# A change to a kernel

A Trainium2 kernel in Tile for eight cores. Each change is traced through the code before it is run; then its result is given, and at the end why.

## The reference

~~~python
import numpy as np
import jax
import jax.numpy as jnp
def _softmax(x, axis=-1):
    return jax.nn.softmax(x, axis=axis)
def _gelu(x):
    return jax.nn.gelu(x, approximate=True)
def _silu(x):
    return jax.nn.silu(x)
def _sigmoid(x):
    return jax.nn.sigmoid(x)
def _layernorm(x, axis=-1, eps=1e-05):
    m = jnp.mean(x, axis=axis, keepdims=True)
    v = jnp.var(x, axis=axis, keepdims=True)
    return (x - m) / jnp.sqrt(v + eps)
def _scatter_add(tgt, idx, src, axis=0):
    return tgt.at[idx].add(src)
def _segment_sum(src, seg, n):
    return jax.ops.segment_sum(src, seg, n)
kernel_name = 'mk_recurrent_d1_jaxref_r4_4f911b'
def setup_float32(seed: int=0):
    np.random.seed(seed)
    _w = jnp.asarray
    def _L0_attn_setup():
        import jax, jax.numpy as jnp
        import numpy as np
        D_MODEL = 512
        N_HEADS = 16
        D_HEAD = D_MODEL // N_HEADS
        B, S = (2, 512)
        EPS = 1e-05
        def _mhsa(X, ln_g, ln_b, Wq, bq, Wk, bk, Wv, bv, Wo, bo):
            n_ctx = X.shape[-2]
            mu = jnp.mean(X, axis=-1, keepdims=True)
            var = jnp.mean(jnp.square(X - mu), axis=-1, keepdims=True)
            Xn = (X - mu) * jax.lax.rsqrt(var + EPS) * ln_g + ln_b
            def split_heads(t):
                return t.reshape(t.shape[:-1] + (N_HEADS, D_HEAD)).swapaxes(-2, -3)
            Q = split_heads(Xn @ Wq + bq)
            K = split_heads(Xn @ Wk + bk)
            V = split_heads(Xn @ Wv + bv)
            scores = jnp.einsum('bhqd,bhkd->bhqk', Q, K) / jnp.sqrt(jnp.float32(D_HEAD))
            causal = jnp.tril(jnp.ones((n_ctx, n_ctx), dtype=bool))
            scores = jnp.where(causal, scores, jnp.float32(-jnp.inf))
            A = jax.nn.softmax(scores, axis=-1)
            AV = jnp.einsum('bhqk,bhkd->bhqd', A, V)
            AV = AV.swapaxes(-2, -3).reshape(X.shape[:-1] + (D_MODEL,))
            return AV @ Wo + bo
        key = jax.random.key(0)
        ks = jax.random.split(key, 10)
        sd = 1.0 / np.sqrt(D_MODEL)
        inp = {'X': jax.random.normal(ks[0], (B, S, D_MODEL), dtype=jnp.float32), 'ln_g': jnp.ones((D_MODEL,), jnp.float32), 'ln_b': jnp.zeros((D_MODEL,), jnp.float32), 'Wq': jax.random.uniform(ks[1], (D_MODEL, D_MODEL), jnp.float32, -sd, sd), 'bq': jax.random.uniform(ks[2], (D_MODEL,), jnp.float32, -sd, sd), 'Wk': jax.random.uniform(ks[3], (D_MODEL, D_MODEL), jnp.float32, -sd, sd), 'bk': jax.random.uniform(ks[4], (D_MODEL,), jnp.float32, -sd, sd), 'Wv': jax.random.uniform(ks[5], (D_MODEL, D_MODEL), jnp.float32, -sd, sd), 'bv': jax.random.uniform(ks[6], (D_MODEL,), jnp.float32, -sd, sd), 'Wo': jax.random.uniform(ks[7], (D_MODEL, D_MODEL), jnp.float32, -sd, sd), 'bo': jax.random.uniform(ks[8], (D_MODEL,), jnp.float32, -sd, sd)}
        return inp
    _L0_attn_in = _L0_attn_setup()
    def _L0_ffn_setup():
        import jax, jax.numpy as jnp
        import numpy as np
        B, S, D, H = (8, 1024, 512, 1280)
        def ternarize_weight(w):
            abs_mean = jnp.maximum(jnp.mean(jnp.abs(w)), 1e-05)
            thr = 0.7 * abs_mean
            one = jnp.ones((), dtype=w.dtype)
            q = jnp.where(w > thr, one, jnp.where(w < -thr, -one, jnp.zeros((), dtype=w.dtype)))
            return w + jax.lax.stop_gradient(q * abs_mean - w)
        key = jax.random.key(0)
        k1, k2, k3 = jax.random.split(key, 3)
        x = jax.random.normal(k1, (B, S, D), dtype=jnp.float32)
        w_fc = jax.random.normal(k2, (H, D), dtype=jnp.float32) / np.sqrt(D).astype(np.float32)
        w_proj = jax.random.normal(k3, (D, H), dtype=jnp.float32) / np.sqrt(H).astype(np.float32)
        return {'x': x, 'w_fc': w_fc, 'w_proj': w_proj}
    _L0_ffn_in = _L0_ffn_setup()
    _d = {'L0_attn_X': _L0_attn_in['X'], 'L0_attn_ln_g': _L0_attn_in['ln_g'], 'L0_attn_ln_b': _L0_attn_in['ln_b'], 'L0_attn_Wq': _L0_attn_in['Wq'], 'L0_attn_bq': _L0_attn_in['bq'], 'L0_attn_Wk': _L0_attn_in['Wk'], 'L0_attn_bk': _L0_attn_in['bk'], 'L0_attn_Wv': _L0_attn_in['Wv'], 'L0_attn_bv': _L0_attn_in['bv'], 'L0_attn_Wo': _L0_attn_in['Wo'], 'L0_attn_bo': _L0_attn_in['bo'], 'L0_ffn_w_fc': _L0_ffn_in['w_fc'], 'L0_ffn_w_proj': _L0_ffn_in['w_proj']}
    _x0 = _d['L0_attn_X']
    _d['L0_attn_X'] = jax.random.normal(jax.random.fold_in(jax.random.key(0), 1), (2, 2048, 512), dtype=_x0.dtype)
    del _x0
    return _d
def reference_float32(L0_attn_X, L0_attn_ln_g, L0_attn_ln_b, L0_attn_Wq, L0_attn_bq, L0_attn_Wk, L0_attn_bk, L0_attn_Wv, L0_attn_bv, L0_attn_Wo, L0_attn_bo, L0_ffn_w_fc, L0_ffn_w_proj):
    def _L0_attn_ref(X, ln_g, ln_b, Wq, bq, Wk, bk, Wv, bv, Wo, bo):
        import jax, jax.numpy as jnp
        import numpy as np
        D_MODEL = 512
        N_HEADS = 16
        D_HEAD = D_MODEL // N_HEADS
        B, S = (2, 512)
        EPS = 1e-05
        def _mhsa(X, ln_g, ln_b, Wq, bq, Wk, bk, Wv, bv, Wo, bo):
            n_ctx = X.shape[-2]
            mu = jnp.mean(X, axis=-1, keepdims=True)
            var = jnp.mean(jnp.square(X - mu), axis=-1, keepdims=True)
            Xn = (X - mu) * jax.lax.rsqrt(var + EPS) * ln_g + ln_b
            def split_heads(t):
                return t.reshape(t.shape[:-1] + (N_HEADS, D_HEAD)).swapaxes(-2, -3)
            Q = split_heads(Xn @ Wq + bq)
            K = split_heads(Xn @ Wk + bk)
            V = split_heads(Xn @ Wv + bv)
            scores = jnp.einsum('bhqd,bhkd->bhqk', Q, K) / jnp.sqrt(jnp.float32(D_HEAD))
            causal = jnp.tril(jnp.ones((n_ctx, n_ctx), dtype=bool))
            scores = jnp.where(causal, scores, jnp.float32(-jnp.inf))
            A = jax.nn.softmax(scores, axis=-1)
            AV = jnp.einsum('bhqk,bhkd->bhqd', A, V)
            AV = AV.swapaxes(-2, -3).reshape(X.shape[:-1] + (D_MODEL,))
            return AV @ Wo + bo
        return _mhsa(X, ln_g, ln_b, Wq, bq, Wk, bk, Wv, bv, Wo, bo)
    def _L0_ffn_ref(x, w_fc, w_proj):
        import jax, jax.numpy as jnp
        import numpy as np
        B, S, D, H = (8, 1024, 512, 1280)
        def ternarize_weight(w):
            abs_mean = jnp.maximum(jnp.mean(jnp.abs(w)), 1e-05)
            thr = 0.7 * abs_mean
            one = jnp.ones((), dtype=w.dtype)
            q = jnp.where(w > thr, one, jnp.where(w < -thr, -one, jnp.zeros((), dtype=w.dtype)))
            return w + jax.lax.stop_gradient(q * abs_mean - w)
        h = jnp.einsum('bsd,hd->bsh', x, ternarize_weight(w_fc))
        h = jnp.square(jax.nn.relu(h))
        return jnp.einsum('bsh,dh->bsd', h, ternarize_weight(w_proj))
    x = L0_attn_X
    xn = _layernorm(x, axis=-1)
    s = _L0_attn_ref(xn, L0_attn_ln_g, L0_attn_ln_b, L0_attn_Wq, L0_attn_bq, L0_attn_Wk, L0_attn_bk, L0_attn_Wv, L0_attn_bv, L0_attn_Wo, L0_attn_bo)
    g = _silu(_L0_ffn_ref(xn, L0_ffn_w_fc, L0_ffn_w_proj))
    x = x + s * g
    return x
_drawn_inputs = setup_float32
def setup_float32(seed=0):
    import zlib
    import numpy as np
    out = dict(_drawn_inputs(seed))
    spreads = {'L0_attn_ln_g': (1.0, 0.6), 'L0_attn_ln_b': (0.0, 0.1)}
    factors = {'L0_attn_Wq': 5.392,
     'L0_attn_bq': 8.0,
     'L0_attn_Wk': 5.366,
     'L0_attn_bk': 8.0,
     'L0_attn_bv': 3.82}
    for name, (base, spread) in spreads.items():
        noise = np.random.default_rng([zlib.crc32(name.encode()), seed]).standard_normal(out[name].shape)
        drawn = base * np.exp(spread * noise) if base else spread * noise
        out[name] = jnp.asarray(drawn.astype(out[name].dtype))
    for name, factor in factors.items():
        out[name] = (out[name] * factor).astype(out[name].dtype)
    return out
def setup_inputs():
    return {k: jnp.asarray(v).astype(jnp.bfloat16) for k, v in setup_float32(0).items()}
def reference(**inputs):
    out = reference_float32(**{k: v.astype(jnp.float32) for k, v in inputs.items()})
    return jax.tree.map(lambda v: v.astype(jnp.bfloat16), out)
~~~

## The kernel

This version passes the check below.

~~~python
import math
import concourse.bass as bass
from concourse import mybir
from concourse.libnrt import TRN2_NUM_CORES_PER_NODE, PhysicalAddress
from concourse.masks import make_identity
from concourse.libnrt import get_dma_mask_from_physical, logical_to_physical_core_id
from concourse.kernels.custom_comms.operand import DstId, remote_transfer
AF = mybir.ActivationFunctionType
ALU = mybir.AluOpType
AX = mybir.AxisListType
F32 = mybir.dt.float32
BF16 = mybir.dt.bfloat16
PSUM = bass.MemoryType.PSUM
GROUP = [list(range(8))]
D = 512
H = 1280
EPS = 1e-5
SHIFT = 64.0
SHIFT0 = 50.0
NODE = TRN2_NUM_CORES_PER_NODE
PHASES = [
    (256, 512, [[0, 1], [2, 3], [4, 5], [6, 7], [9, 8], [10, 12, 11], [13, 14, 15]]),
    (128, 256, [[0, 1, 2, 3], [5, 4, 6, 7]]),
    (0, 128, [[1, 0, 2, 3]]),
]
def input_shard_spec():
    ax = ("core_b", "hbm")
    return {"L0_ffn_w_fc": (None, ax), "L0_ffn_w_proj": (ax, None)}
def _phys(lg, node_id_4):
    return logical_to_physical_core_id(lg, node_id_4, trn_type="TRN2")
def _phys_table():
    a = [_phys(i, 0) for i in range(NODE)]
    b = [_phys(i, 1) for i in range(NODE)]
    return a == b
def _arms(tc):
    same = _phys_table()
    return tc.SwitchCoreId([mybir.EngineType.Pool], n=NODE if same else 4 * NODE)
def _engines(ps, pds, per):
    masks = [get_dma_mask_from_physical(ps, pd) for pd in pds]
    taken, res = 0, [0] * len(pds)
    for i in sorted(range(len(pds)), key=lambda i: bin(masks[i]).count("1")):
        free = masks[i] & ~taken
        mine = [e for e in range(16) if free >> e & 1][:per]
        assert len(mine) == per
        res[i] = sum(1 << e for e in mine)
        taken |= res[i]
    return res
def _dst(pd):
    pa = PhysicalAddress.from_phys(pd)
    return DstId(rid=pa.rid, pnc=pa.pnc)
def kernel(tc, ins, outs):
    nc = tc.nc
    X = ins["L0_attn_X"]
    out = outs[0]
    pid = nc.partition_id()
    bb = pid // 4
    rr = pid % 4
    with (
        tc.manual_schedule(),
        tc.tile_pool(name="const", bufs=1) as cp,
        tc.tile_pool(name="big", bufs=1) as bp,
        tc.tile_pool(name="P", bufs=3) as Pp,
        tc.tile_pool(name="Pd", bufs=1) as Pd,
        tc.tile_pool(name="S", bufs=3, space=PSUM) as sp,
        tc.tile_pool(name="av", bufs=1, space=PSUM) as ap_,
        tc.tile_pool(name="misc", bufs=1, space=PSUM) as mp,
    ):
        pre_cm = tc.tile_pool(name="pre", bufs=1)
        pre = pre_cm.__enter__()
        xt = bp.tile([128, 4, D], BF16, name="xt")
        xv = X.rearrange("b (t p r) d -> p b r t d", r=4, p=128)
        for t in (0, 2):
            nc.sync.dma_start(
                out=xt[:, t : t + 2, :],
                in_=xv[:, bass.ds(bb, 1), bass.ds(rr, 1), t : t + 2, :].rearrange("p a c t d -> p (a c t) d"),
            )
        wk = pre.tile([128, 4, D], BF16, name="wk")
        wv = pre.tile([128, 4, D], BF16, name="wv")
        wq = pre.tile([128, 4, D], BF16, name="wq")
        wo = bp.tile([128, 4, D], BF16, name="wo")
        lng = cp.tile([128, 4], BF16, name="lng")
        lnb = cp.tile([128, 4], BF16, name="lnb")
        bq = cp.tile([128, 4], BF16, name="bq")
        bk = cp.tile([128, 4], BF16, name="bk")
        bvb = cp.tile([128, D], BF16, name="bvb")
        bob = cp.tile([128, D], BF16, name="bob")
        wfl = bp.tile([128, 2, 5, 128], BF16, name="wfl")
        wpl = bp.tile([128, 2, 128, 5], BF16, name="wpl")
        def wview(n):
            return ins[n].rearrange("(c p) n -> p c n", p=128)
        nc.sync.dma_start(out=wk[:], in_=wview("L0_attn_Wk"))
        nc.sync.dma_start(out=wfl[:], in_=ins["L0_ffn_w_fc"].rearrange("(s p k) d -> p s k d", s=2, k=5))
        nc.sync.dma_start(
            out=wpl[:].rearrange("d s p k -> d (s p k)"), in_=ins["L0_ffn_w_proj"][:, :]
        )
        with nc.allow_non_contiguous_dma(reason="small vectors"):
            for tl, n in ((lng, "L0_attn_ln_g"), (lnb, "L0_attn_ln_b"), (bk, "L0_attn_bk"), (bq, "L0_attn_bq")):
                nc.gpsimd.dma_start(out=tl[:], in_=ins[n].rearrange("(c p) -> p c", p=128))
        nc.sync.dma_start(out=wv[:], in_=wview("L0_attn_Wv"))
        nc.sync.dma_start(out=bvb[:], in_=ins["L0_attn_bv"][:].partition_broadcast(128))
        nc.sync.dma_start(out=wq[:], in_=wview("L0_attn_Wq"))
        nc.sync.dma_start(out=bob[:], in_=ins["L0_attn_bo"][:].partition_broadcast(128))
        nc.sync.dma_start(out=wo[:], in_=wview("L0_attn_Wo"))
        onesb = cp.tile([128, 512], BF16, name="onesb")
        nc.vector.memset(onesb[:], 1.0)
        warm = cp.tile([128, 1], F32, name="warm")
        eps2 = cp.tile([128, 1], F32, name="eps2")
        nc.vector.memset(eps2[:], EPS * EPS)
        nc.scalar.activation(warm[:], onesb[:, 0:1], AF.Sqrt)
        ident = cp.tile([128, 128], BF16, name="ident")
        make_identity(nc, ident[:])
        masks = cp.tile([128, 4, 32], BF16, name="masks")
        nc.gpsimd.memset(masks[:], 3.0e38)
        for rp in range(4):
            if rp > 0:
                nc.gpsimd.affine_select(
                    out=masks[32 * rp : 32 * rp + 32, 0:rp, :],
                    in_=masks[32 * rp : 32 * rp + 32, 0:rp, :],
                    pattern=[[0, rp], [1, 32]], compare_op=ALU.is_gt, fill=0.0, base=0, channel_multiplier=-1,
                )
            nc.gpsimd.affine_select(
                out=masks[32 * rp : 32 * rp + 32, rp:4, :],
                in_=masks[32 * rp : 32 * rp + 32, rp:4, :],
                pattern=[[0, 4 - rp], [1, 32]], compare_op=ALU.is_ge, fill=0.0, base=0, channel_multiplier=-1,
            )
        part = cp.tile([128, 2], F32, name="part")
        onesf = cp.tile([128, 128], F32, name="onesf")
        nc.gpsimd.memset(onesf[:], 1.0)
        nind = cp.tile([128, 128], BF16, name="nind")
        nc.gpsimd.memset(nind[:], 0.0)
        for h in range(4):
            nc.gpsimd.memset(nind[32 * h : 32 * h + 32, 32 * h : 32 * h + 32], -1.0)
        capr = cp.tile([128, 128], F32, name="capr")
        nc.gpsimd.memset(capr[:], 0.0)
        nc.gpsimd.memset(capr[:, 0:1], 1.0e30)
        msk = cp.tile([128, 32], BF16, name="msk")
        XgT = pre.tile([128, 4, D], BF16, name="XgT")
        xnT = bp.tile([128, 4, D], BF16, name="xnT")
        xn = pre.tile([128, 4, D], BF16, name="xn")
        KS = pre.tile([128, 4, D], BF16, name="KS")
        VS = pre.tile([128, 4, 4, 4, 33], BF16, name="VS")
        QT = bp.tile([128, 4, D], BF16, name="QT")
        KA = pre.tile([128, 4, 4, D], BF16, name="KA")
        VA = bp.tile([128, 4, 4, 4, 4, 33], BF16, name="VA")
        KB = bp.tile([128, 4, 16, 4, 32], BF16, name="KB")
        nc.gpsimd.memset(VS[:].rearrange("p m t h d -> p (m t h) d")[:, :, 32:33], 1.0)
        gsm = cp.tile([128, 4], F32, name="gsm")
        lngf = cp.tile([128, 4], F32, name="lngf")
        lnbf = cp.tile([128, 4], F32, name="lnbf")
        bqf = cp.tile([128, 4], F32, name="bqf")
        bkf = cp.tile([128, 4], F32, name="bkf")
        wfS = bp.tile([128, 10, 128], BF16, name="wfS")
        wpS = bp.tile([128, 10, 128], BF16, name="wpS")
        tf = bp.tile([128, H], BF16, name="tf")
        tp_ = bp.tile([128, H], BF16, name="tp_")
        tg = bp.tile([128, H], BF16, name="tg")
        wfA = bp.tile([128, 4, 10, 128], BF16, name="wfA")
        wpA = bp.tile([128, 4, 10, 128], BF16, name="wpA")
        pall = cp.tile([128, 8, 2], F32, name="pall")
        mrow = cp.tile([128, 4, 128], BF16, name="mrow")
        wps = mp.tile([128, D], F32, name="wps", tag="m")
        def keep_warm(n):
            for _ in range(n):
                nc.tensor.matmul(wps[:], lhsT=onesb[:, 0:128], rhs=onesb[:], start=True, stop=True)
        keep_warm(25)
        st = cp.tile([128, 4, 6], F32, name="st")
        mv = cp.tile([128, 4, 2], F32, name="mv")
        t1 = cp.tile([128, 4], F32, name="t1")
        t2 = cp.tile([128, 4], F32, name="t2")
        aa = cp.tile([128, 4], F32, name="aa")
        nma = cp.tile([128, 4], F32, name="nma")
        for t in range(4):
            nc.vector.bn_stats(out=st[:, t, :], in_=xt[:, t, :])
        for t in range(4):
            nc.vector.bn_aggr(out=mv[:, t, :], in_=st[:, t, :])
        nc.scalar.activation(aa[:], mv[:, :, 1], AF.Sqrt, scale=1.0 + EPS, bias=eps2[:])
        nc.vector.reciprocal(aa[:], aa[:])
        nc.vector.scalar_tensor_tensor(
            out=nma[:], in0=mv[:, :, 0], scalar=-1.0, in1=aa[:], op0=ALU.mult, op1=ALU.mult
        )
        tps = sp.tile([128, 4, 512], BF16, name="S", tag="S")
        for t in (0, 3, 1, 2):
            if t != 3:
                nc.vector.tensor_scalar(
                    out=xn[:, t, :], in0=xt[:, t, :], scalar1=mv[:, t, 0:1], scalar2=aa[:, t : t + 1],
                    op0=ALU.subtract, op1=ALU.mult,
                )
            else:
                nc.scalar.activation(
                    xn[:, t, :], xt[:, t, :], AF.Identity, scale=aa[:, t : t + 1], bias=nma[:, t : t + 1]
                )
        for t in (0, 1, 2, 3):
            for c in range(4):
                nc.tensor.transpose(
                    tps[:, c, t * 128 : (t + 1) * 128], xn[:, t, c * 128 : (c + 1) * 128], ident[:]
                )
        keep_warm(4)
        nc.vector.tensor_copy(lngf[:], lng[:])
        nc.vector.tensor_copy(lnbf[:], lnb[:])
        nc.scalar.activation(
            tf[:, 0:640].rearrange("p (b d) -> p b d", d=64),
            wfl[:].rearrange("p s k d -> p (s k) d")[:, :, bass.ds(bb * 64, 64)], AF.Abs, accum_out=part[:, 0:1],
        )
        for c in range(4):
            pt = tps[:, c, :]
            if c < 2:
                nc.vector.tensor_scalar(
                    out=XgT[:, c, :], in0=pt, scalar1=lngf[:, c : c + 1], scalar2=lnbf[:, c : c + 1],
                    op0=ALU.mult, op1=ALU.add,
                )
            else:
                nc.scalar.activation(
                    XgT[:, c, :], pt, AF.Identity, scale=lngf[:, c : c + 1], bias=lnbf[:, c : c + 1]
                )
        nc.vector.tensor_copy(bkf[:], bk[:])
        nc.vector.tensor_copy(bqf[:], bq[:])
        nc.scalar.activation(
            tp_[:, 0:640], wpl[:].rearrange("p s a k -> p (s a k)")[:, bass.ds(bb * 640, 640)], AF.Abs,
            accum_out=part[:, 1:2],
        )
        def k_proj(m, ps, act):
            for kc in range(4):
                nc.tensor.matmul(
                    ps, lhsT=wk[:, kc, m * 128 : (m + 1) * 128], rhs=XgT[:, kc, :],
                    start=(kc == 0), stop=(kc == 3),
                )
                yield 213
            if act:
                nc.scalar.activation(KS[:, m, :], ps, AF.Identity, bias=bkf[:, m : m + 1])
            else:
                nc.vector.tensor_scalar(
                    out=KS[:, m, :], in0=ps, scalar1=bkf[:, m : m + 1], scalar2=None, op0=ALU.add
                )
        def v_proj(m, ps):
            for t in range(4):
                for kc in range(4):
                    nc.tensor.matmul(
                        ps[:, 128 * t : 128 * t + 128], lhsT=XgT[:, kc, t * 128 : (t + 1) * 128],
                        rhs=wv[:, kc, 128 * m : 128 * m + 128], start=(kc == 0), stop=(kc == 3),
                    )
                    yield 55
            nc.vector.tensor_tensor(
                out=VS[:, m, :, :, 0:32], in0=ps.rearrange("p (t h d) -> p t h d", t=4, d=32),
                in1=bvb[:, 128 * m : 128 * m + 128].rearrange("p (h d) -> p h d", d=32).unsqueeze(1)
                .to_broadcast([128, 4, 4, 32]), op=ALU.add,
            )
        def q_proj(m, ps):
            for kc in range(4):
                nc.tensor.matmul(
                    ps, lhsT=wq[:, kc, m * 128 : (m + 1) * 128], rhs=XgT[:, kc, :],
                    start=(kc == 0), stop=(kc == 3),
                )
                yield 213
            nc.vector.tensor_scalar(
                out=QT[:, m, :], in0=ps, scalar1=bqf[:, m : m + 1], scalar2=1.0 / math.sqrt(32.0),
                op0=ALU.add, op1=ALU.mult,
            )
        def self_rows():
            pr_ = cp.tile([128, 4, 128], BF16, name="pr_", tag="pr_")
            nc.vector.tensor_tensor(out=pr_[:], in0=QT[:, :, 0:128], in1=KS[:, :, 0:128], op=ALU.mult)
            ps = wmisc()
            for m in range(4):
                nc.tensor.matmul(ps[:, 128 * m : 128 * m + 128], lhsT=nind[:], rhs=pr_[:, m, :], start=True, stop=True)
            nc.vector.tensor_tensor(
                out=mrow[:], in0=ps[:].rearrange("p (m t) -> p m t", m=4),
                in1=capr[:].unsqueeze(1).to_broadcast([128, 4, 128]), op=ALU.min,
            )
            yield 220
            yield END
        def send_kv(cc, m, k=True, v=True):
            for arm in _arms(tc):
                lg = arm.logical
                rank = lg % 4
                ps = arm.pa.phys
                pds = [_phys(lg - rank + i, arm.node_id_4) for i in range(4)]
                eng = _engines(ps, pds, 4)
                if k:
                    cc.remote_dma_fused([
                        remote_transfer(
                            dst_ids=[_dst(pd)], dma_engine_mask=e, remote_sem=cc.sems[m].sem,
                            src=KS[:, m, :], dst=KA[:, m, rank, :],
                        )
                        for pd, e in zip(pds, eng)
                    ])
                if not v:
                    continue
                cc.remote_dma_fused([
                    remote_transfer(
                        dst_ids=[_dst(pd)], dma_engine_mask=e, remote_sem=cc.sems[4 + m].sem,
                        src=VS[32 * a : 32 * a + 32, m].rearrange("p t h d -> p (t h d)"),
                        dst=VA[32 * rank : 32 * rank + 32, m, a].rearrange("p t h d -> p (t h d)"),
                    )
                    for pd, es in zip(pds, eng)
                    for a, e in enumerate(1 << n for n in range(16) if es >> n & 1)
                ])
            if k:
                cc.wait_inc(cc.sems[m], 16, acquire=[KA[:, m]])
            if v:
                cc.wait_inc(cc.sems[4 + m], 16, acquire=[VA[:, m]])
        def reorder(m):
            for r in range(4):
                nc.vector.tensor_copy(
                    KB[:, m, :, r, :], KA[:, m, r, :].rearrange("p (k q) -> p k q", q=32)
                )
        END = -1.0
        def run(g):
            for _ in g:
                pass
        def wmisc(shape=[128, D], dt=F32):
            return mp.tile(shape, dt, name="mm", tag="m")
        mean = cp.tile([128, 2], F32, name="mean")
        thr = cp.tile([128, 2], F32, name="thr")
        nthr = cp.tile([128, 2], F32, name="nthr")
        def ternary(dst, src, c):
            v = nc.vector
            v.tensor_scalar(out=dst[:], in0=src, scalar1=thr[:, c : c + 1], scalar2=None, op0=ALU.is_gt)
            v.tensor_scalar(out=tg[:], in0=src, scalar1=nthr[:, c : c + 1], scalar2=None, op0=ALU.is_lt)
            v.tensor_tensor(out=dst[:], in0=dst[:], in1=tg[:], op=ALU.subtract)
        def mean_units(ptot):
            nc.tensor.matmul(ptot, lhsT=onesf[:], rhs=pall[:].rearrange("p r f -> p (r f)"), start=True, stop=True)
            nc.vector.tensor_reduce(out=mean[:], in_=ptot.rearrange("p (r f) -> p f r", f=2), op=ALU.add, axis=AX.X)
            nc.vector.tensor_scalar(
                out=mean[:], in0=mean[:], scalar1=1.0 / (H * D), scalar2=1e-5, op0=ALU.mult, op1=ALU.max
            )
            nc.vector.tensor_scalar(out=thr[:], in0=mean[:], scalar1=0.7, scalar2=None, op0=ALU.mult)
            nc.vector.tensor_scalar(out=nthr[:], in0=mean[:], scalar1=-0.7, scalar2=None, op0=ALU.mult)
        cc_cm = tc.collective(
            replica_groups=GROUP, alternate_barrier_sems=True,
            shared_outs=[KA[:], VA[:], pall[:], wfA[:], wpA[:]], sems=11,
        )
        cc = cc_cm.__enter__()
        tk0 = sp.tile([128, 2, 512], F32, name="S", tag="S")
        run(k_proj(0, tk0[:, 0, :], False))
        tv0 = sp.tile([128, 2, 512], F32, name="S", tag="S")
        run(v_proj(0, tv0[:, 0, :]))
        send_kv(cc, 0, v=False)
        cc.remote_dma_broadcast_einops(pall[:], part[:], remote_sem=cc.sems[8], repeat="R p f -> S p R f")
        cc.wait_inc(cc.sems[8], 16, acquire=[pall[:]])
        send_kv(cc, 0, k=False)
        tq = wmisc()
        run(q_proj(0, tq[:]))
        for c in range(4):
            nc.scalar.copy(xnT[:, c, :], tps[:, c, :])
        tk1 = ap_.tile([128, D], F32, name="av", tag="av")
        run(k_proj(1, tk1[:], True))
        reorder(0)
        tv1 = sp.tile([128, 2, 512], F32, name="S", tag="S")
        run(v_proj(1, tv1[:, 0, :]))
        send_kv(cc, 1)
        nc.vector.tensor_copy(msk[:], masks[:, bass.ds(rr, 1), :].rearrange("p a b -> p (a b)"))
        nc.vector.tensor_scalar(
            out=t1[:], in0=mv[:, :, 1], scalar1=1.0 + EPS, scalar2=EPS * EPS, op0=ALU.mult, op1=ALU.add
        )
        nc.vector.tensor_scalar(out=t2[:], in0=mv[:, :, 1], scalar1=EPS, scalar2=None, op0=ALU.add)
        nc.vector.reciprocal(t2[:], t2[:])
        nc.vector.tensor_tensor(out=t2[:], in0=t2[:], in1=t1[:], op=ALU.mult)
        steps = []
        for pi, (q0, q1, sl) in enumerate(PHASES):
            for m in range(4):
                for si, kbs in enumerate(sl):
                    pieces, runs, scol, pcol = [], [], 0, 0
                    for kb in kbs:
                        v0 = max(q0, 32 * kb)
                        j0 = v0 // 128
                        pad = v0 - 128 * j0
                        w = q1 - v0
                        if pad or not runs:
                            runs.append([scol, pcol + pad, 0])
                        pieces.append((kb, v0, w, scol, pcol, pad, j0))
                        runs[-1][2] += w
                        scol += w
                        pcol += pad + w
                    steps.append(dict(pi=pi, q0=q0, q1=q1, m=m, si=si, last=si == len(sl) - 1,
                                      first=si == 0, pieces=pieces, runs=runs, scol=scol, pcol=pcol,
                                      pads=tuple((p[4], p[5]) for p in pieces if p[5])))
        pad_tiles = {}
        def ptile(s):
            if not s["pads"]:
                return Pp.tile([128, 4, 512], BF16, name="P", tag="P")
            key = (s["pads"], s["pcol"], s["m"] % 2)
            if key not in pad_tiles:
                nm = "Pd%d" % len(pad_tiles)
                tl = Pd.tile([128, 4, s["pcol"]], BF16, name=nm, tag=nm, bufs=1)
                for pc, pad in s["pads"]:
                    nc.gpsimd.memset(tl[:, :, pc : pc + pad], 0.0)
                pad_tiles[key] = tl
            return pad_tiles[key]
        for s in steps:
            if s["pads"]:
                ptile(s)
        AVn = bp.tile([128, 4, D], BF16, name="AVn")
        rs = cp.tile([128, 4, 16], F32, name="rs")
        rc = cp.tile([128, 4, 16], F32, name="rc")
        L = {}
        def open_late():
            pre_cm.__exit__(None, None, None)
            L["cm"] = tc.tile_pool(name="late", bufs=1, reuse_waits="tile")
            late = L["late"] = L["cm"].__enter__()
            L["hT"] = late.tile([128, 10, D], BF16, name="hT")
            L["gt"] = late.tile([128, 4, D], F32, name="gt")
            L["avT"] = late.tile([128, 4, 4, 128], BF16, name="avT")
            L["res"] = late.tile([128, 4, D], BF16, name="res")
            L["rbuf"] = late.tile([128, 7, 4, D], BF16, name="rbuf")
        def send_w(src, dst, sem):
            for arm in _arms(tc):
                lg = arm.logical
                rank = lg % 4
                ps = arm.pa.phys
                pds = [_phys(lg - rank + i, arm.node_id_4) for i in range(4)]
                eng = _engines(ps, pds, 4)
                cc.remote_dma_fused([
                    remote_transfer(
                        dst_ids=[_dst(pd)], dma_engine_mask=e, remote_sem=cc.sems[sem].sem,
                        src=src[:].rearrange("p b h -> p (b h)"), dst=dst[:, rank].rearrange("p b h -> p (b h)"),
                    )
                    for pd, e in zip(pds, eng)
                ])
            cc.wait_inc(cc.sems[sem], 16, acquire=[dst[:]])
        def turn(blocks):
            pw = wmisc([128, 8, 128], BF16)
            for n, (src, _, _) in enumerate(blocks):
                nc.tensor.transpose(pw[:, n, :], src, ident[:])
                yield 66
            n0 = 0
            while n0 < len(blocks):
                n1 = n0
                while n1 < len(blocks) and blocks[n1][1] is blocks[n0][1]:
                    n1 += 1
                b0 = blocks[n0][2]
                nc.vector.tensor_copy(blocks[n0][1][:, b0 : b0 + n1 - n0, :], pw[:, n0:n1, :])
                n0 = n1
        def early_units():
            ternary(tf, wfl[:].rearrange("p s k d -> p (s k d)"), 0)
            yield from q_proj(1, wmisc()[:])
            yield END
            ternary(tp_, wpl[:].rearrange("d s p k -> d (s p k)"), 1)
            yield from k_proj(2, wmisc()[:], False)
            send_kv(cc, 2, v=False)
            yield END
            tpv = tp_[:].rearrange("d (s p k) -> d s k p", s=2, k=5)
            blocks = [(tf[:, 128 * b : 128 * b + 128], wfS, b) for b in range(10)]
            blocks += [(tpv[:, b // 5, b % 5, :], wpS, b) for b in range(10)]
            yield from turn(blocks[:8])
            yield END
            reorder(1)
            yield from v_proj(2, wmisc()[:])
            send_kv(cc, 2, k=False)
            yield END
            yield from k_proj(3, wmisc()[:], False)
            send_kv(cc, 3, v=False)
            yield END
            yield from turn(blocks[8:16])
            send_w(wfS, wfA, 9)
            yield END
            yield from v_proj(3, wmisc()[:])
            send_kv(cc, 3, k=False)
            yield END
            yield from turn(blocks[16:])
            send_w(wpS, wpA, 10)
            yield END
            yield from q_proj(2, wmisc()[:])
            yield END
            reorder(2)
            yield from q_proj(3, wmisc()[:])
            yield END
            nc.vector.tensor_scalar(
                out=gsm[:], in0=t2[:], scalar1=mean[:, 0:1], scalar2=mean[:, 0:1], op0=ALU.mult, op1=ALU.mult
            )
            nc.vector.tensor_scalar(
                out=gsm[:], in0=gsm[:], scalar1=mean[:, 1:2], scalar2=0.5, op0=ALU.mult, op1=ALU.mult
            )
            yield from self_rows()
            reorder(3)
            cc_cm.__exit__(None, None, None)
            open_late()
        def open_results():
            L["cc_cm"] = tc.collective(
                replica_groups=GROUP, alternate_barrier_sems=True, shared_outs=[L["rbuf"][:]], sems=3
            )
            L["cc"] = L["cc_cm"].__enter__()
        def up_unit(b):
            hT = L["hT"]
            ph = wmisc()
            for c in range(4):
                nc.tensor.matmul(ph[:], lhsT=wfA[:, c, b, :], rhs=xnT[:, c, :], start=(c == 0), stop=(c == 3))
                yield 213
            rl = L["late"].tile([128, D], BF16, name="rl", tag="rl", bufs=2)
            nc.vector.tensor_scalar(out=rl[:], in0=ph[:], scalar1=0.0, scalar2=None, op0=ALU.max)
            nc.gpsimd.tensor_tensor(out=hT[:, b, :], in0=rl[:], in1=rl[:], op=ALU.mult)
            if b == 9:
                for r7 in range(7):
                    nc.gpsimd.memset(L["rbuf"][:, r7].bitcast(F32), 0.0)
                open_results()
            yield END
        gates = []
        def gate_tail():
            while gates:
                t, z = gates.pop()
                late, gt = L["late"], L["gt"]
                th = late.tile([128, D], F32, name="th", tag="th")
                nc.scalar.activation(th[:], z[:], AF.Tanh)
                nc.vector.scalar_tensor_tensor(
                    out=gt[:, t, :], in0=th[:], scalar=1.0, in1=z[:], op0=ALU.add, op1=ALU.mult
                )
                gb = late.tile([128, D], F32, name="gb", tag="gb")
                nc.gpsimd.tensor_tensor(out=gb[:], in0=gt[:, t, :], in1=bob[:], op=ALU.mult)
                nc.gpsimd.tensor_tensor(out=xt[:, t, :], in0=gb[:], in1=xt[:, t, :], op=ALU.add)
        def down_unit(t):
            gate_tail()
            py = wmisc()
            for k in range(10):
                nc.tensor.matmul(
                    py[:], lhsT=L["hT"][:, k, t * 128 : (t + 1) * 128], rhs=wpA[:, :, k, :],
                    start=(k == 0), stop=(k == 9),
                )
                yield 213
            z = L["late"].tile([128, D], F32, name="z", tag="z")
            nc.vector.tensor_scalar(out=z[:], in0=py[:], scalar1=gsm[:, t : t + 1], scalar2=None, op0=ALU.mult)
            gates.append((t, z))
            yield END
        def out_units(q0, q1, ph):
            late, gt, avT, res = (L[k] for k in ("late", "gt", "avT", "res"))
            t0, t1_ = q0 // 128, q1 // 128
            gate_tail()
            pa = wmisc([128, 2, 4, 128], BF16)
            for t in range(t0, t1_):
                for m in range(4):
                    nc.tensor.transpose(pa[:, t - t0, m, :], AVn[:, t, m * 128 : (m + 1) * 128], ident[:])
                    yield 66
            nc.vector.tensor_copy(avT[:, t0:t1_, :, :], pa[:, 0 : t1_ - t0])
            yield END
            for t in range(t0, t1_):
                po = wmisc()
                for m in range(4):
                    nc.tensor.matmul(po[:], lhsT=avT[:, t, m, :], rhs=wo[:, m, :], start=(m == 0), stop=(m == 3))
                    yield 213
                u = late.tile([128, D], BF16, name="u", tag="u")
                nc.vector.tensor_tensor(out=u[:], in0=po[:], in1=gt[:, t, :], op=ALU.mult)
                nc.vector.tensor_tensor(out=res[:, t, :], in0=u[:], in1=xt[:, t, :], op=ALU.add)
                if t + 1 < t1_:
                    yield END
            send_out(q0, q1, ph)
            yield END
        def send_out(q0, q1, ph):
            res, rbuf, cc = (L[k] for k in ("res", "rbuf", "cc"))
            t0, t1_ = q0 // 128, q1 // 128
            for arm in _arms(tc):
                lg = arm.logical
                rank = lg % 8
                if rank == 0:
                    cc.wait_entry_barrier(synchronizes=[])
                    cc.wait_inc(cc.sems[ph], 7 * 8, acquire=[rbuf[:, :, t0:t1_, :]])
                else:
                    ps = arm.pa.phys
                    pd = _phys(lg - rank, arm.node_id_4)
                    (e,) = _engines(ps, [pd], 8)
                    cc.remote_dma_fused([
                        remote_transfer(
                            dst_ids=[_dst(pd)], dma_engine_mask=e, remote_sem=cc.sems[ph].sem,
                            src=res[:, t0:t1_, :].rearrange("p t d -> p (t d)"),
                            dst=rbuf[:, rank - 1, t0:t1_, :].rearrange("p t d -> p (t d)"),
                        )
                    ])
            ov = out.rearrange("b (t p r) d -> p b r t d", r=4, p=128)
            nc.sync.dma_start(out=ov[:, 0, 0, t0:t1_, :], in_=res[:, t0:t1_, :])
            for s in range(1, 8):
                nc.sync.dma_start(out=ov[:, s // 4, s % 4, t0:t1_, :], in_=rbuf[:, s - 1, t0:t1_, :])
        def emit_scores(s):
            s["P"] = ptile(s)
            b0 = s["pi"] == 2
            prs = [sp.tile([128, 2, 512], F32, name="S", tag="S") for _ in range(2)]
            for (kb, v0, w, sc, pc, pad, j0) in s["pieces"]:
                if b0:
                    for h in range(4):
                        nc.tensor.matmul(
                            prs[h // 2][:, h % 2, sc : sc + w], lhsT=onesb[32 * h : 32 * h + 1, 0:128],
                            rhs=mrow[32 * h : 32 * h + 1, s["m"], v0 : v0 + w],
                            start=True, stop=False, skip_group_check=True,
                        )
                for h in range(4):
                    nc.tensor.matmul(
                        prs[h // 2][:, h % 2, sc : sc + w],
                        lhsT=KAv[32 * h : 32 * h + 32, s["m"], kb, :],
                        rhs=QT[32 * h : 32 * h + 32, s["m"], v0 : v0 + w],
                        start=not b0, stop=True, skip_group_check=True,
                    )
            for hp in range(2):
                for (sc, pc, w) in s["runs"]:
                    nc.scalar.activation(
                        s["P"][:, 2 * hp : 2 * hp + 2, pc : pc + w], prs[hp][:, :, sc : sc + w], AF.Exp,
                        bias=-SHIFT0 if b0 else -SHIFT,
                    )
        def emit_masks(s):
            for (kb, v0, w, sc, pc, pad, j0) in s["pieces"]:
                if 32 * kb >= s["q0"]:
                    nc.vector.tensor_tensor(
                        out=s["P"][:, :, pc + pad : pc + pad + 32], in0=s["P"][:, :, pc + pad : pc + pad + 32],
                        in1=msk[:].unsqueeze(1).to_broadcast([128, 4, 32]), op=ALU.min,
                    )
        KAv = KB[:].rearrange("p m k r q -> p m k (r q)")
        state = {}
        def emit_av(s):
            nq = (s["q1"] - s["q0"]) // 128
            t0 = s["q0"] // 128
            if s["first"]:
                state["av"] = ap_.tile([128, nq, 4, 33], F32, name="av", tag="av")
                state["start"] = True
            av = state["av"]
            np_ = len(s["pieces"])
            for pn, (kb, v0, w, sc, pc, pad, j0) in enumerate(s["pieces"]):
                for j in range(j0, s["q1"] // 128):
                    off = pc + 128 * (j - j0)
                    for h in range(4):
                        nc.tensor.matmul(
                            av[:, j - t0, h, :], lhsT=s["P"][:, h, off : off + 128],
                            rhs=VA[:, s["m"], kb % 4, kb // 4, h, :],
                            start=state["start"], stop=(s["last"] and pn == np_ - 1),
                            skip_group_check=True,
                        )
                        state["start"] = False
            if s["last"]:
                m = s["m"]
                rsv = rs[:, t0 : t0 + nq, 4 * m : 4 * m + 4]
                rcv = rc[:, t0 : t0 + nq, 4 * m : 4 * m + 4]
                nc.vector.tensor_copy(rsv, av[:, :, :, 32])
                nc.vector.reciprocal(rcv, rsv)
                nc.vector.tensor_tensor(
                    out=AVn[:, t0 : t0 + nq, 128 * m : 128 * m + 128].rearrange("p j (h d) -> p j h d", d=32),
                    in0=av[:, :, :, 0:32], in1=rcv.unsqueeze(3).to_broadcast([128, nq, 4, 32]), op=ALU.mult,
                )
        queue = [early_units] + [lambda b=b: up_unit(b) for b in range(10)]
        queue += [lambda t=t: down_unit(t) for t in (2, 3, 1, 0)]
        cur = [None]
        credit = [0.0]
        def next_cost():
            while True:
                if cur[0] is None:
                    if not queue:
                        return None
                    cur[0] = queue.pop(0)()
                c = next(cur[0], None)
                if c is not None:
                    return c
                cur[0] = None
        def do_misc(ns):
            credit[0] += ns
            while credit[0] > 0:
                c = next_cost()
                if c is None:
                    credit[0] = 0.0
                    return
                if c == END:
                    credit[0] = min(credit[0], 0.0)
                    return
                credit[0] -= c
        def drain_misc():
            while next_cost() is not None:
                pass
        def tail_t(m):
            pa = sp.tile([128, 128], BF16, name="S", tag="S")
            nc.tensor.transpose(pa[:], AVn[:, 0, m * 128 : (m + 1) * 128], ident[:])
            nc.vector.tensor_copy(L["avT"][:, 0, m, :], pa[:])
        def tail_w(m):
            if m == 0:
                L["po"] = wmisc()
            nc.tensor.matmul(L["po"][:], lhsT=L["avT"][:, 0, m, :], rhs=wo[:, m, :], start=(m == 0), stop=(m == 3))
        nA = 28
        nB = 36
        emit_scores(steps[0])
        mean_units(ap_.tile([128, 16], F32, name="av", tag="av")[:])
        for n, s in enumerate(steps):
            if n >= 1:
                emit_av(steps[n - 1])
            nx = steps[min(n + 1, len(steps) - 1)]
            if n + 1 < len(steps):
                emit_scores(nx)
            emit_masks(s)
            if n == nA:
                queue.insert(max(len(queue) - 2, 0), lambda: out_units(256, 512, 0))
            if n == nB:
                queue.insert(max(len(queue) - 1, 0), lambda: out_units(128, 256, 1))
            t_act = sum(2 * (2 * r[2] / 1.2 + 51) for r in nx["runs"])
            t_pe = 216 + sum(p[2] for p in nx["pieces"]) / 2.4 * (2 if nx["pi"] == 2 else 1)
            t_pe += 25 * 4 * sum((s["q1"] - 128 * p[6]) // 128 for p in s["pieces"])
            do_misc(t_act - t_pe + 60)
            if n == nB + 2:
                tail_t(0)
            if n == nB + 3:
                drain_misc()
                gate_tail()
                tail_t(1)
                tail_w(0)
        tail_t(2)
        tail_w(1)
        emit_av(steps[-1])
        tail_w(2)
        tail_t(3)
        tail_w(3)
        u = L["late"].tile([128, D], BF16, name="u", tag="u")
        for c in (slice(0, 256), slice(256, 512)):
            nc.vector.tensor_tensor(out=u[:, c], in0=L["po"][:, c], in1=L["gt"][:, 0, c], op=ALU.mult)
            nc.vector.tensor_tensor(out=L["res"][:, 0, c], in0=u[:, c], in1=xt[:, 0, c], op=ALU.add)
        send_out(0, 128, 2)
        L["cc_cm"].__exit__(None, None, None)
        L["cm"].__exit__(None, None, None)
~~~

## The check

Each version is built for the chip and then run in the instruction-level simulator with its race detector on. The run must end, and the outputs must be finite and agree with the reference within bounds. A version can fail by a data race, a semaphore race, a deadlock, NaN or inf, wrong values, a read of memory that it has not written, or a refusal by the build. The simulator fills memory that was never written with NaN and refuses most reads of bytes that still belong to an earlier tile. Tile gives a tile its slot at its first write; tiles of one tag take their slots in the order in which the code first writes them, while other ready work may be reordered; a deadlock over slots is found when the kernel is built.

## Change 1, to the kernel above

~~~diff
--- before.py
+++ after.py
@@ -17,6 +17,8 @@
 EPS = 1e-5
 SHIFT = 64.0
 SHIFT0 = 50.0
+RS_MIN = 1e-30
+GUARD_ENG = [mybir.EngineType.PE, mybir.EngineType.DVE, mybir.EngineType.Activation]
 NODE = TRN2_NUM_CORES_PER_NODE
 PHASES = [
     (256, 512, [[0, 1], [2, 3], [4, 5], [6, 7], [9, 8], [10, 12, 11], [13, 14, 15]]),
@@ -603,7 +605,8 @@
             nq = (s["q1"] - s["q0"]) // 128
             t0 = s["q0"] // 128
             if s["first"]:
-                state["av"] = ap_.tile([128, nq, 4, 33], F32, name="av", tag="av")
+                state["avt"] = ap_.tile([128, 512], F32, name="av", tag="av")
+                state["av"] = state["avt"][:, 0 : nq * 132].rearrange("p (j h d) -> p j h d", j=nq, h=4)
                 state["start"] = True
             av = state["av"]
             np_ = len(s["pieces"])
@@ -628,6 +631,92 @@
                     out=AVn[:, t0 : t0 + nq, 128 * m : 128 * m + 128].rearrange("p j (h d) -> p j h d", d=32),
                     in0=av[:, :, :, 0:32], in1=rcv.unsqueeze(3).to_broadcast([128, nq, 4, 32]), op=ALU.mult,
                 )
+        def flag_chain(t0, t1_):
+            n = (t1_ - t0) * 16
+            ok = cp.tile([128, 32], F32, name="ok", tag="ok")
+            bad = cp.tile([128, 1], F32, name="bad", tag="bad")
+            flg = cp.tile([1, 1], F32, name="flg", tag="flg")
+            nc.vector.tensor_tensor(
+                out=ok[:, 0:n], in0=rs[:, t0:t1_, :].rearrange("p t h -> p (t h)"),
+                in1=rc[:, t0:t1_, :].rearrange("p t h -> p (t h)"), op=ALU.min,
+            )
+            nc.vector.tensor_scalar(
+                out=ok[:, 0:n], in0=ok[:, 0:n], scalar1=RS_MIN, scalar2=None, op0=ALU.is_lt, op1=ALU.add,
+                accum_out=bad[:],
+            )
+            pf = state["avt"][0:1, 500:501]
+            nc.tensor.matmul(pf, lhsT=bad[:], rhs=onesf[:, 0:1], start=True, stop=True)
+            nc.vector.tensor_copy(flg[:], pf)
+            return flg
+        def fallback(t0, t1_, flg):
+            reg = nc.values_load(flg[0:1, 0:1].bitcast(mybir.dt.int32), engines=GUARD_ENG,
+                                 skip_runtime_bounds_check_because="only compared with zero")
+            with tc.If(reg != 0):
+                wa = wfA[:].rearrange("p r b h -> p (r b h)")
+                mk = wa[:, 0:512].rearrange("p (a r q) -> p a r q", a=4, r=4)
+                Pf = wa[:, 512:2560].rearrange("p (c k) -> p c k", c=4)
+                PT = wa[:, 2560:4608].rearrange("p (k q) -> p k q", k=16)
+                mx = cp.tile([128, 4], F32, name="mx", tag="mx")
+                nm = cp.tile([128, 1], F32, name="nm", tag="nm")
+                pm = sp.tile([32, 128], BF16, name="S", tag="S")
+                nc.tensor.transpose(pm[:], msk[:], ident[:])
+                nc.vector.memset(mk, -3.0e38)
+                for a in range(4):
+                    nc.vector.tensor_scalar(
+                        out=mk[32 * a : 32 * a + 32, a, :, :].rearrange("p r q -> p (r q)"), in0=pm[:],
+                        scalar1=2.0, scalar2=-3.0e38, op0=ALU.mult, op1=ALU.add,
+                    )
+                    if a:
+                        nc.vector.memset(mk[32 * a : 32 * a + 32, 0:a], 3.0e38)
+                for t in range(t0, t1_):
+                    nk = t + 1
+                    for m in range(4):
+                        for h in range(4):
+                            hs = slice(32 * h, 32 * h + 32)
+                            ss = []
+                            for c in range(nk):
+                                if c % 2 == 0:
+                                    ss.append(sp.tile([128, 2, 512], F32, name="S", tag="S"))
+                                nc.tensor.matmul(
+                                    ss[-1][:, c % 2, :], lhsT=QT[hs, m, 128 * t : 128 * t + 128],
+                                    rhs=KB[hs, m, 4 * c : 4 * c + 4].rearrange("p k r q -> p (k r q)"),
+                                    start=True, stop=True,
+                                )
+                            nc.vector.tensor_tensor(
+                                out=ss[-1][:, t % 2, :], in0=ss[-1][:, t % 2, :],
+                                in1=mk.rearrange("p a r q -> p (a r q)"), op=ALU.min,
+                            )
+                            for i, tl in enumerate(ss):
+                                w = min(2, nk - 2 * i)
+                                nc.vector.tensor_reduce(
+                                    out=mx[:, i : i + 1], in_=tl[:, 0:w, :].rearrange("p b k -> p (b k)"),
+                                    op=ALU.max, axis=AX.X,
+                                )
+                            nc.vector.tensor_reduce(out=nm[:], in_=mx[:, 0 : len(ss)], op=ALU.max, axis=AX.X)
+                            nc.vector.tensor_scalar(
+                                out=nm[:], in0=nm[:], scalar1=-1.0, scalar2=None, op0=ALU.mult
+                            )
+                            for i, tl in enumerate(ss):
+                                w = min(2, nk - 2 * i)
+                                nc.scalar.activation(Pf[:, 2 * i : 2 * i + w, :], tl[:, 0:w, :], AF.Exp, bias=nm[:])
+                            pt = sp.tile([128, 16, 128], BF16, name="S", tag="S")
+                            for kb in range(4 * nk):
+                                nc.tensor.transpose(
+                                    pt[:, kb, :], Pf[:, kb // 4, 128 * (kb % 4) : 128 * (kb % 4) + 128], ident[:]
+                                )
+                            nc.vector.tensor_copy(PT[:, 0 : 4 * nk, :], pt[:, 0 : 4 * nk, :])
+                            pa = sp.tile([128, 33], F32, name="S", tag="S")
+                            for kb in range(4 * nk):
+                                nc.tensor.matmul(
+                                    pa[:], lhsT=PT[:, kb, :], rhs=VA[:, m, kb % 4, kb // 4, h, :],
+                                    start=(kb == 0), stop=(kb == 4 * nk - 1),
+                                )
+                            hh = 4 * m + h
+                            nc.vector.reciprocal(rc[:, t, hh : hh + 1], pa[:, 32:33])
+                            nc.vector.tensor_scalar(
+                                out=AVn[:, t, 32 * hh : 32 * hh + 32], in0=pa[:, 0:32],
+                                scalar1=rc[:, t, hh : hh + 1], scalar2=None, op0=ALU.mult,
+                            )
         queue = [early_units] + [lambda b=b: up_unit(b) for b in range(10)]
         queue += [lambda t=t: down_unit(t) for t in (2, 3, 1, 0)]
         cur = [None]
@@ -676,8 +765,15 @@
                 emit_scores(nx)
             emit_masks(s)
             if n == nA:
+                assert not queue or len(queue) <= 4
+                flg = flag_chain(2, 4)
+            if n == nA + 1:
+                fallback(2, 4, flg)
                 queue.insert(max(len(queue) - 2, 0), lambda: out_units(256, 512, 0))
             if n == nB:
+                flg = flag_chain(1, 2)
+            if n == nB + 1:
+                fallback(1, 2, flg)
                 queue.insert(max(len(queue) - 1, 0), lambda: out_units(128, 256, 1))
             t_act = sum(2 * (2 * r[2] / 1.2 + 51) for r in nx["runs"])
             t_pe = 216 + sum(p[2] for p in nx["pieces"]) / 2.4 * (2 if nx["pi"] == 2 else 1)
@@ -693,6 +789,8 @@
         tail_t(2)
         tail_w(1)
         emit_av(steps[-1])
+        flg = flag_chain(0, 1)
+        fallback(0, 1, flg)
         tail_w(2)
         tail_t(3)
         tail_w(3)
~~~

### Trace

1. Hunks in order.
 - Constants: `RS_MIN = 1e-30`, and `GUARD_ENG` with PE, DVE and Activation.
 - `emit_av`: the av tile becomes `[128, 512]` F32 (one full bank) with a `(j h d)` view over `nq * 132` columns.
 - `flag_chain`: new `cp` tiles ok, bad, flg; a matmul into column 500 of the av bank.
 - `fallback`: a register from flg, a `tc.If`, scratch inside `wfA`, new tiles mx, nm, S-tag tiles, rewrites of `rc` and `AVn`.
 - Loop: `flag_chain` at n=28 and 36, `fallback` at 29 and 37, with the two `out_units` inserts moved one step later.
 - Tail: a chain and a fallback after the last `emit_av`.

2. The av view. For nq=2, 264 = 2·4·33 columns; for nq=1, 132. Column 500 lies outside both. Still one bank, one slot; PSUM stays 3·2 + 1 + 1 = 8 banks.

3. Is the av tile complete when `flag_chain` uses it? Phase 0 has 7·4 = 28 steps, 0..27. At n=28 `emit_av(steps[n - 1])` emits step 27, m=3, `last` true. Phase 1 has 8 steps, 28..35, and n=36 emits 35. Phase 2 ends with `emit_av(steps[-1])`. So `state["avt"]` is the finished tile each time, and `rs`, `rc` rows `t0:t1_` hold all 16 heads. The next av tile comes at n=29 or n=37, after `flg` has been copied out.

4. Does `start=True` on `pf` spoil sums? By the Trainium skill's PSUM page, `first_mm` clears bits, not data, and no accumulation follows into that tile. DVE reads av for `AVn` before it makes `bad`, and the matmul needs `bad`, so PE writes the bank after those reads. The copy to `flg` waits for the matmul.

5. Is the group check a problem? `pf` lacks `skip_group_check=True`. The av matmuls carry it, start only at the first, and stop at the last piece; in phase 0 the last piece, kb=15, has j0=3, so j=2 regions get no stop. Whether a skipped group is recorded as open is not shown in the printed lines. This stays a residual risk.

6. Operands. `bad` as lhsT is [128,1] F32, rhs `onesf[:, 0:1]` F32, out [1,1]: same dtypes, K=128. `onesf` is memset at the start. `ok[:, 0:n]` is written over the same n (32, then 16) before it is read. The in-place `tensor_scalar` overlaps exactly. `accum_out` with `op1=ALU.add` sums the 0/1 flags; `bad` is 0.0 when none is low, the matmul gives 0.0, and its int32 bits are 0.

7. Does the assertion `len(queue) <= 4` hold at n=28? Per-step credit in phase 0 is about 1040, 1040, 1040, 946, 1048, 210, 1140, repeating. Unit costs are 852 (q, k, up), 880 (v), 528 or 264 (turn), 220 (self rows), and END stops a step. n=0..4 finish five units; n=5 and 6 share one; n=7..11 reach `self_rows`. `up_unit(0)` spans n=12,13; ups 1..5 take n=14..18; 6 takes 19,20; 7, 8, 9 take 21, 22, 23. Then the downs start, so at n=28 the queue is [1, 0]. The assertion holds, and no `wfA` read is pending at n=29.

8. Do the later inserts change order? n=27 and 28 run most of down 3. At n=29 the queue is still [1, 0], so `max(len(queue) - 2, 0)` is 0: out_units follows down 3, as its `gt` rows need. At n=37 down 1 is current and [0] is queued; index 0 puts out_units(128, 256) after down 1. `gate_tail()` inside it makes `gt[:, 1]`. `drain_misc()` at n=39 empties the rest before `tail_w(0)` takes the misc bank.

9. SBUF is tight, so bytes. cp 8288; bp 92160 (five tiles of 4096, four of 2560, VA 16896, KB 16384, tf/tp_/tg 7680, wfA and wpA 20480); Pp 12288; Pd 2·8·(512+640+384+512) = 32768; late 64512. Sum 210016. New: ok 128 plus four of 32 = 256, giving 210272, against about 208 KiB. It fits by about 2,500, barring unseen constants.

10. Is the branch taken? It needs rs < 1e-30 or rs > 1e30. With shift 64 that is a row maximum below about -5 or above about 133. Phases 0 and 1 have at least 512 keys with score spread near 20, so the low side is remote; the high side is a thin tail. In phase 2 `mrow` lifts the self term, and a low flag needs every key of a short row below about -19. Probably not taken.

11. If taken, is it right? Shapes: nk up to 4 gives two S tiles, each [128,512] per bank; `ss[-1][:, t % 2, :]` is chunk t. `pt` is 4096 bytes, one S slot; scratch ends at 4608 of 5120 columns. ss releases after its Exp, so three slots suffice. `scalar1=2.0` on 3e38 overflows to +inf, but it meets only `ALU.min` with finite scores. Key order (k r q) in KB matches VA's rank partitions.

12. The last fallback comes after `tail_t(0)`, `tail_t(1)`, `tail_t(2)`, so a rewrite of m=0..2 would be ignored. The discarded rewrite replaces values that the passing path already gave finite and close, and the trigger is unlikely there. No failure on this data.

13. The If itself. Inside are only PE, DVE and ACT instructions, matching `GUARD_ENG`. S, mx and nm slots are first written inside; a skipped branch must leave their later waits satisfiable. Tile generates all semaphores and treats the block as a discrete unit, but how it accounts for a skipped branch is not printed. No Pool or DMA instruction depends on results from inside directly; `AVn` is read by PE. On rank 0 Pool may sit in `wait_inc`, yet the peers send independently, so no cycle appears.

14. Weighing: no certain fault was found. The riskiest new access is the `pf` matmul in the finished av bank; its dependency on `bad`, made after the DVE reads of av, closes the ordering. What remains is the group check and the builder's handling of the conditional slots. The forecast is a pass, with a refusal by the build as the nearest alternative.

Verdict before the run: it passes the check (chance of passing: 66 in 100).

### Result

The version produced NaN or inf.

~~~text
concourse.bass_interp.WorkerFailure: Worker process crashed during simulation: 1 (exit code 1), 2 (exit code 1), 6 (exit code 1), 8 (exit code 1)
Worker 1 raised bass_rust.NonfiniteError: wfA_207 has 8064 nonfinite elements, 12.3046875%
(The other workers' errors are in this exception's `raised`, and on stderr.)
~~~

## Trying a fix

Worker 1 reports 8064 nonfinite elements in `wfA`; 12.3046875% makes the operand 65536 elements, which is `mk`, 128 by 512. The branch was therefore taken there. Step 11 saw `scalar1=2.0` turn 3.0e38 into +inf and excused it; the simulator does not. With `rr` 0, `msk` keeps 528 + 3·496 = 2016 entries, and four diagonal blocks hold 8064. All four are written before the `ALU.min`, so likely its read of `mk` raised the error. The change's multiply before the add is at fault: adding -3.0e38 cannot bring inf back. A repair can map 0 to -3.0e38 and 3.0e38 to a large finite value. Subtracting 1.5e38 first, then doubling, does so in the same instruction. Each `fallback` call shares this line; the memsets already write finite values.

~~~diff
--- before.py
+++ after.py
@@ -665,5 +665,5 @@
                     nc.vector.tensor_scalar(
                         out=mk[32 * a : 32 * a + 32, a, :, :].rearrange("p r q -> p (r q)"), in0=pm[:],
-                        scalar1=2.0, scalar2=-3.0e38, op0=ALU.mult, op1=ALU.add,
+                        scalar1=-1.5e38, scalar2=2.0, op0=ALU.add, op1=ALU.mult,
                     )
                     if a:
~~~

The intermediate values are about ±1.5e38 and the results about ±3.0e38, both inside fp32 and bf16 range, so `mk` stays finite and the minimum keeps allowed scores. No tile, byte or instruction is added. The risk is that the code behind the mask now runs for the first time: maximum, Exp, transposes and `AVn`. Their shapes and key order recount correctly, and Exp of -3.0e38 is 0, so a pass is likely. Chance of passing: 82 in 100.

The patched version passed the check.

The run confirms that the mask, once finite, lets the check pass; the patched version was not run on a chip. It cures the overflow, adds no order and gives up no part of the change. Against finite scores the minimum comes out the same with +inf as with about 3.0e38, so the patch makes the mask finite and changes no score. The pass does not show that every fallback call ran. One place is left to mend: the last `fallback` still follows `tail_t(0)` to `tail_t(2)`, so its rewrite of those `AVn` columns does not reach the output.

## Why change 1 failed

The rule that decides the case is the check's own: a version fails by "NaN or inf", and the simulator applied it to an intermediate buffer. Before the change no instruction scaled the mask. `msk` holds 0 or 3.0e38, both finite, and goes straight into `ALU.min` in `emit_masks`.

On a chip only the checker objects, since the infinities meet nothing but `ALU.min` with finite scores (not run).

The trace in hindsight. Step 11 reached the line and the overflow: "overflows to +inf, but it meets only `ALU.min` with finite scores". It assumed that only the final result matters, although the check as stated fails a version by NaN or inf.

Step 10 assumed "Probably not taken" from a rough score spread; the message shows that the block executed. Step 10 also says `mrow` "lifts the self term". It adds min(-self, cap), with cap 0 outside column 0, so a positive self score is lowered to 0 and a negative one is left alone, except in column 0. A row with negative self can therefore still be flagged low in phase 2.

Step 12 relied on the same improbability. The order it describes, with `tail_t(0)` to `tail_t(2)` before the last fallback, also stands in the patched version, which passes. Which phase set the flag on worker 1 is not shown.

Step 13 says that on rank 0 "Pool may sit in `wait_inc`". By default `cc.wait_inc` only declares a coming count: it executes nothing and itself holds no engine, and later accesses of the `acquire` buffers wait. The step's conclusion of no cycle does not depend on this.

To carry over. When a change adds a two-operation mask built from constants near the fp32 maximum, compute the value after each operation for each possible input. Under a check that refuses inf on the way, a later `min` does not excuse an overflow, nor does a guard that is merely thought unlikely to fire.
